# Graph attention layer, then two steps of top-p attention and diffusion

A Trainium2 kernel in Tile, and a series of changes to it. Each change is traced through the code, then its result is given.

The first part is a graph attention layer over 2708 nodes in 22 row tiles. It takes destination columns in chunks of up to four tiles, accumulates each head in a `po` bank, and runs five stages per tile (`turned` to `asked`) from the `later` table. Each of the two steps that follow takes 11 pairs of tiles: `Logits` builds scores, `search` finds a top-p threshold per row, `attended` multiplies the kept weights by `va`, and `mixed` combines the result with two diffused terms. The diffused terms come from `part`, which sums up to four tiles at a time in the PSUM tiles `q0` to `q3`, scales them into `xfb_d`, and is spread through the pair loop as queued closures. Tile derives the waits from the order in which the code traces accesses, and `tc.manual_schedule` keeps that order on PE, ACT, DVE and SP in the step loop.

## The inputs

The reference program's inputs, by name, type and shape:

~~~text
x: float32 [2708, 512]
adj: float32 [2708, 2708]
L0_gnn_W: float32 [8, 512, 64]
L0_gnn_b: float32 [8, 64]
L0_gnn_a_self: float32 [8, 64]
L0_gnn_a_neigh: float32 [8, 64]
L1_gnn_W1: float32 [512, 64]
L1_gnn_W2: float32 [64, 64]
L1_gnn_W3: float32 [512, 64]
L1_gnn_U1: float32 [2, 512, 512]
L1_gnn_U2: float32 [2, 512, 512]
L1_gnn_U3: float32 [2, 512, 512]
L1_gnn_gamma: float32 [512]
L1_gnn_beta: float32 [512]
~~~

## The kernel

This version passes the check below. Parts that the changes do not touch are left out, as marked.

~~~python
import math
from contextlib import ExitStack
import concourse.bass as bass
import concourse.tile as tile
from concourse import mybir
from concourse.masks import make_identity
from concourse._compat import with_exitstack
F32 = mybir.dt.float32
BF16 = mybir.dt.bfloat16
I32 = mybir.dt.int32
U8 = mybir.dt.uint8
F32R = mybir.dt.float32r
AF = mybir.ActivationFunctionType
OP = mybir.AluOpType
AX = mybir.AxisListType
PSUM = bass.MemoryType.PSUM
DRAM = bass.MemoryType.DRAM
PE = mybir.EngineType.PE
ACT = mybir.EngineType.Activation
DVE = mybir.EngineType.DVE
SP = mybir.EngineType.SP
P = 128
LEAKY_ALPHA = 0.2
LN_EPS = 1e-5
P_NUC = 0.9
X_LO = math.exp(-4.0)
X_HI = 1.003
BISECT_STEPS = 28
GUESS = ((0.715, -0.82, 0.4), (0.711, -0.798, 0.392))
ABOUT = (0.88, 1.0, 1.12)
CURVE = 0.4
CAP = 0.06
AIM = (4.0, 8.0)
ROUNDS = (2, 4)
MORE_ROUNDS = 3
NEXT = (8, 16)
TINY = 2.0 ** -80
ROUND = 1.5 * 2.0 ** 23
# ... lines 39 to 58 left out
):
    nc = tc.nc
    N, D = x.shape
    H, _, DH = w_gat.shape
    DA = w1.shape[1]
    STEPS = u1.shape[0]
    assert D == H * DH == 512 and STEPS == 2 and DA == 64
    KD = D // P
    NT = -(-N // P)
    rows = [min(P, N - i * P) for i in range(NT)]
    cols = [slice(i * P, i * P + rows[i]) for i in range(NT)]
    NFULL = N // P
    NCH = -(-N // 512)
    CW = -(-(-(-N // NCH)) // 4) * 4
    chunks = [(c, min(c + CW, N)) for c in range(0, N, CW)]
    TG = 4
    tgroups = [list(range(g, min(g + TG, NT))) for g in range(0, NT, TG)]
    G = 2
    pairs = [list(range(g, min(g + G, NT))) for g in range(0, NT, G)]
    quads = [list(range(g, min(g + 2 * G, NT))) for g in range(0, NT, 2 * G)]
    dram = ctx.enter_context(tc.tile_pool(name="dram", bufs=1, space=DRAM))
    const = ctx.enter_context(tc.tile_pool(name="const", bufs=1))
    xb_d = dram.tile([N, D], F32, name="xb_d")
    va_d = dram.tile([N, D], F32, name="va_d")
    y_d = dram.tile([N, D], F32, name="y_d")
    kq_d = [dram.tile([P, 2, NT * P], F32, name=f"kq_d{s}") for s in range(STEPS)]
    s_d = dram.tile([NT * P, NT * P], F32, name="s_d")
    vhl_d = dram.tile([NT * P, 2, D], F32, name="vhl_d")
    fhl_d = dram.tile([NT * P, 2, D], F32, name="fhl_d")
    bhl_d = dram.tile([NT * P, 2, D], F32, name="bhl_d")
    xfb_d = dram.tile([2, N, D], F32, name="xfb_d")
    xa_d = dram.tile([N, D], F32, name="xa_d")
    en_d = dram.tile([H, N], F32, name="en_d")
    rank_d = dram.tile([NT * P], BF16, name="rank_d")
    ident = const.tile([P, P], F32, name="ident")
    make_identity(nc, ident)
    nhalf = const.tile([P, 1], F32, name="nhalf")
    nc.vector.memset(nhalf, -0.5)
    rsum = const.tile([P, NT], F32, name="rsum")
    csum = const.tile([P, NT], F32, name="csum")
    rinv = const.tile([P, NT], F32, name="rinv")
    cinv = const.tile([P, NT], F32, name="cinv")
    ratio = const.tile([P, NT], F32, name="ratio")
    def row_bcast(ap, n):
        return bass.AP(tensor=ap.tensor, offset=ap.offset, ap=[[0, P], [1, n]])
    def moments(pool, src, pr):
        st = pool.tile([P, 6], F32, name="ln_st")
        mv = pool.tile([P, 2], F32, name="ln_mv")
        rs = pool.tile([P, 1], F32, name="ln_rs")
        nc.vector.bn_stats(st[:pr], src)
        nc.vector.bn_aggr(mv[:pr], st[:pr])
        nc.gpsimd.tensor_scalar(rs[:pr], mv[:pr, 1:2], LN_EPS, None, op0=OP.add)
        nc.gpsimd.tensor_tensor(rs[:pr], rs[:pr], nhalf[:pr], OP.pow)
        return mv[:pr, 0:1], rs[:pr]
    def transposed(pool, psum, src, pr, name):
        pt = psum.tile([P, KD, P], F32, name="t")
        for k in range(KD):
            nc.tensor.transpose(pt[:, k, :pr], src[:pr, k * P:(k + 1) * P], ident[:pr, :pr])
        dst = pool.tile([P, KD, P], F32, name=name)
        nc.scalar.copy(dst[:, :, :pr], pt[:, :, :pr])
        return dst
    kw = const.tile([P, KD, 2 * DA], F32, name="kw")
    def project(pool, pk, v_t, t, s):
        pr = rows[t]
        for k in range(KD):
            nc.tensor.matmul(pk[:, :pr], lhsT=kw[:, k, :], rhs=v_t[:, k, :pr], start=(k == 0), stop=(k == KD - 1))
        big = pool.tile([P, P], F32, name="kq_b")
        hl = pool.tile([P, 2, P], F32, name="kq_hl")
        if pr < P:
            nc.gpsimd.memset(hl, 0.0)
        nc.scalar.copy(hl[:, 1, :pr], pk[:, :pr])
        nc.scalar.mul(big[:, :pr], pk[:, :pr], 4097.0)
        high, x = hl[:, 0, :pr], hl[:, 1, :pr]
        nc.gpsimd.tensor_tensor(high, big[:, :pr], x, op=OP.subtract)
        nc.gpsimd.tensor_tensor(high, big[:, :pr], high, op=OP.subtract)
        nc.gpsimd.tensor_tensor(x, x, high, op=OP.subtract)
        nc.gpsimd.dma_start(out=kq_d[s][:, :, t * P:(t + 1) * P], in_=hl)
    def split_rows(pool, eng, x, t, to):
        pr = rows[t]
        hl = pool.tile([P, 2, D], F32, name="split_hl")
        if pr < P:
            nc.gpsimd.memset(hl, 0.0)
        nc.vector.tensor_scalar(hl[:pr, 0].bitcast(I32), x.bitcast(I32), -4096, None, op0=OP.bitwise_and)
        eng.tensor_tensor(hl[:pr, 1], x, hl[:pr, 0], op=OP.subtract)
        nc.gpsimd.dma_start(out=to[t * P:(t + 1) * P], in_=hl)
    C = 1.0 - LEAKY_ALPHA
    DV = DH + 1
    HG = 4
    hgroups = [list(range(g, min(g + HG, H))) for g in range(0, H, HG)]
    NB = -(-NT // TG)
# ... lines 149 to 152 left out
    with ExitStack() as l0:
        big = l0.enter_context(tc.tile_pool(name="l0", bufs=1))
        fw = big.tile([P, NT, H, DV], F32, name="fw")
        kk = big.tile([P, NT, H], F32, name="kk")
        b_b = big.tile([P, D], F32, name="b_b")
        fsum = big.tile([P, D], F32, name="fsum")
        lone = big.tile([P, NT], F32, name="lone")
        lone_n = big.tile([P, NT], F32, name="lone_n")
        cpart = big.tile([P, NT, len(tchunks)], F32, name="cpart")
        nc.sync.dma_start(out=b_b, in_=row_bcast(b_gat, D))
        beta_b = big.tile([P, D], F32, name="beta_b")
        nc.sync.dma_start(out=beta_b, in_=row_bcast(beta, D))
        with tc.tile_pool(name="l0w", bufs=1) as wp, tc.tile_pool(name="l0p", bufs=2) as pp, \
                tc.tile_pool(name="l0ps", bufs=2, space=PSUM) as ps:
            def cleared(t):
                pr = rows[t]
                xt = pp.tile([P, D], F32, name="xt", bufs=3)
                nc.sync.dma_start(out=xt[:pr], in_=x[cols[t], :])
                h = pp.tile([P, D], F32, name="h", bufs=3)
                mean, rs = moments(pp, xt[:pr], pr)
                nc.vector.tensor_scalar(h[:pr], xt[:pr], mean, rs, op0=OP.subtract, op1=OP.mult)
                nc.gpsimd.tensor_scalar(h[:pr], h[:pr], 0.0, None, op0=OP.max)
                return h
            hts = [cleared(t) for t in range(min(2, NT))]
            w_sb = wp.tile([P, KD, D], F32, name="w_sb")
# ... lines 178 to 182 left out
            wa = wp.tile([P, KD, 2 * H], F32, name="wa")
            for i, vec in enumerate((a_self, a_neigh)):
                v_b = pp.tile([P, D], F32, name="v_b")
                nc.sync.dma_start(out=v_b, in_=row_bcast(vec, D))
                for k in range(KD):
                    prod = pp.tile([P, D], F32, name="prod")
# ... lines 189 to 193 left out
            w1_sb = wp.tile([P, KD, DA], F32, name="w1_sb")
            w2_sb = wp.tile([DA, DA], F32, name="w2_sb")
            w1_t = wp.tile([DA, KD, P], F32, name="w1_t")
            nc.sync.dma_start(out=w1_sb, in_=w1.rearrange("(k p) a -> p k a", p=P))
            nc.sync.dma_start(out=w2_sb, in_=w2)
            pw_t = ps.tile([P, KD, P], F32, name="tp")[:DA]
# ... lines 200 to 202 left out
            pw = ps.tile([P, D], F32, name="pf")[:, :KD * DA].rearrange("p (k a) -> p k a", k=KD)
# ... lines 204 to 206 left out
            hs = wp.tile([P, KD, NT], F32, name="hs")
            for t in range(NT):
                pr = rows[t]
                h = hts[t]
                pt = ps.tile([P, KD, P], F32, name="tp")
                h_t = pp.tile([P, KD, P], F32, name="h_t")
# ... lines 213 to 219 left out
                pf = ps.tile([P, D], F32, name="pf")
                pe = ps.tile([P, 2 * H], F32, name="pe")
# ... lines 222 to 229 left out
                if t % TG == 0:
                    es = pp.tile([P, TG, H], F32, name="es")
# ... lines 232 to 234 left out
                if t % TG == TG - 1 or t == NT - 1:
                    pr_t = ps.tile([TG * H, P], F32, name="pr_t")
                    nc.tensor.transpose(pr_t, es.rearrange("p t h -> p (t h)"), ident)
                    r_t = pp.tile([TG * H, P], F32, name="r_t")
# ... lines 239 to 245 left out
            hsum = wp.tile([P, KD], F32, name="hsum")
            nc.vector.tensor_reduce(hsum, hs, axis=AX.X, op=OP.add)
            psum_f = ps.tile([P, D], F32, name="pf")
            for k in range(KD):
                hsum_b = pp.tile([P, P], F32, name="hsum_b")
# ... lines 251 to 254 left out
        adjp = l0.enter_context(tc.tile_pool(name="l0adj", bufs=2))
        rbp = l0.enter_context(tc.tile_pool(name="l0r", bufs=2))
        tp = l0.enter_context(tc.tile_pool(name="l0t", bufs=10))
        work = l0.enter_context(tc.tile_pool(name="l0work", bufs=2))
        small = l0.enter_context(tc.tile_pool(name="l0small", bufs=3))
        halves = l0.enter_context(tc.tile_pool(name="l0halves", bufs=1))
        ps_o = l0.enter_context(tc.tile_pool(name="l0pso", bufs=6, space=PSUM))
        ps_t = l0.enter_context(tc.tile_pool(name="l0pst", bufs=1, space=PSUM))
        def row_sums(t):
            pr = rows[t]
            arow = adjp.tile([P, N], F32, name="arow", bufs=1)
            nc.sync.dma_start(out=arow[:pr], in_=adj[cols[t], :])
            nc.scalar.activation(arow[:pr], arow[:pr], AF.Copy, accum_out=rsum[:pr, t:t + 1])
            nc.gpsimd.tensor_scalar(lone[:pr, t:t + 1], rsum[:pr, t:t + 1], 0.0, None, op0=OP.is_equal)
            nc.gpsimd.tensor_scalar(lone_n[:pr, t:t + 1], lone[:pr, t:t + 1], float(N), None, op0=OP.mult)
        def shares(grp, n0, cw):
            r_b = rbp.tile([P, HG, 512], F32, name="r_b")
            nc.sync.dma_start(
                out=r_b[:, :len(grp), :cw],
                in_=bass.AP(tensor=en_d.tensor, offset=en_d.offset + grp[0] * N + n0,
                            ap=[[0, P], [N, len(grp)], [1, cw]]))
            return r_b
        def finished(t, o_t, c0, bank):
# ... lines 278 to 280 left out
            def turned():
                xt = work.tile([P, D], F32, name="xt0", bufs=3)
                nc.sync.dma_start(out=xt[:pr], in_=x[cols[t], :])
                held.append(xt)
                for g, grp in enumerate(hgroups):
                    pn = bank(g)
                    pns.append(pn[:, :HG * DV].rearrange("p (h d) -> p h d", h=HG))
                    for i, hd in enumerate(grp):
                        nc.tensor.transpose(pns[g][:pr, i, :], o_t[:, hd, c0:c0 + pr], ident[:DV, :DV])
            def shared():
                den = small.tile([P, H], F32, name="den")
                rden = small.tile([P, H], F32, name="rden")
                o = work.tile([P, D], F32, name="o", bufs=3)
                held.append(o)
                o3 = o.rearrange("p (h d) -> p h d", h=H)
                for pn, grp in zip(pns, hgroups):
                    nc.vector.tensor_scalar(den[:pr, grp[0]:grp[-1] + 1], pn[:pr, :, DH],
                                            lone_n[:pr, t:t + 1], None, op0=OP.add)
                nc.vector.reciprocal(rden[:pr], den[:pr])
                for pn, grp in zip(pns, hgroups):
                    s = slice(grp[0], grp[-1] + 1)
                    nc.vector.scalar_tensor_tensor(o3[:pr, s, :], f3[:pr, s, :], lone[:pr, t:t + 1],
                                                   pn[:pr, :, :DH], op0=OP.mult, op1=OP.add)
                nc.gpsimd.tensor_mul(o3[:pr], o3[:pr], rden[:pr].unsqueeze(2).to_broadcast([pr, H, DH]))
                nc.gpsimd.tensor_add(o[:pr], o[:pr], b_b[:pr])
            def normed():
                xt, o = held
                nc.vector.scalar_tensor_tensor(o[:pr], o[:pr], 0.0, xt[:pr], op0=OP.max, op1=OP.add)
                held.extend(moments(small, o[:pr], pr))
                nc.gpsimd.tensor_add(xt[:pr], o[:pr], beta_b[:pr])
                nc.gpsimd.dma_start(out=xb_d[cols[t], :], in_=xt[:pr])
            def cleared():
                _, o, mean, rs = held
                v = work.tile([P, D], F32, name="v", bufs=3)
                held.append(v)
                nc.vector.tensor_scalar(o[:pr], o[:pr], mean, rs, op0=OP.subtract, op1=OP.mult)
                nc.scalar.activation(v[:pr], o[:pr], AF.Relu)
                nc.gpsimd.dma_start(out=va_d[cols[t], :], in_=v[:pr])
            def asked():
                v = held[4]
                pt = bank(0).rearrange("p (k d) -> p k d", k=KD)
                for k in range(KD):
                    nc.tensor.transpose(pt[:, k, :pr], v[:pr, k * P:(k + 1) * P], ident[:pr, :pr])
                v_t = work.tile([P, KD, P], F32, name="v_t", bufs=2)
                nc.scalar.copy(v_t[:, :, :pr], pt[:, :, :pr])
                split_rows(halves, nc.gpsimd, v[:pr], t, vhl_d)
                project(halves, bank(1), v_t, t, 0)
            return [turned, shared, normed, cleared, asked]
        later = {}
        for ci, tiles in enumerate(tchunks):
# ... lines 331 to 334 left out
            for t in range(NT):
                pr = rows[t]
                a_c.append(adjp.tile([P, 512], F32, name="a_c", bufs=NT + 2))
                nc.sync.dma_start(out=a_c[t][:pr, :cw], in_=adj_t[cols[t], n0:n1])
                s_c = small.tile([P, 512], F32R, name="s_c", bufs=4)
                wide = len(tiles) * P
                if pr < P or cw < wide:
                    nc.gpsimd.memset(s_c.bitcast(F32), 0.0)
                nc.scalar.activation(s_c[:pr, :cw], a_c[t][:pr, :cw], AF.Copy,
                                     accum_out=cpart[:pr, t, ci:ci + 1])
                if t in tiles:
                    d = slice(t * P - n0, t * P - n0 + pr)
                    nc.gpsimd.tensor_tensor(s_c[:pr, d], s_c[:pr, d].bitcast(F32), ident[:pr, :pr], op=OP.add)
                nc.sync.dma_start(out=s_d[t * P:(t + 1) * P, n0:n0 + wide], in_=s_c[:, :wide].bitcast(F32))
            for t in tiles:
                row_sums(t)
            r_bs += [shares(grp, n0, cw) for grp in hgroups[1:]]
            o_t = work.tile([DV, H, 512], F32, name="o_t", bufs=1)
            for grp, r_b in zip(hgroups, r_bs):
                po = [ps_o.tile([P, 512], F32, name="po")[:DV] for _ in grp]
                for t in range(NT):
                    pr = rows[t]
                    for i, hd in enumerate(grp):
                        e = tp.tile([P, 512], F32, name="e")
                        nc.vector.scalar_tensor_tensor(e[:pr, :cw], r_b[:pr, i, :cw], kk[:pr, t, hd:hd + 1],
                                                       a_c[t][:pr, :cw], op0=OP.max, op1=OP.mult)
                        nc.tensor.matmul(po[i][:, :cw], lhsT=fw[:pr, t, hd, :], rhs=e[:pr, :cw],
                                         start=(t == 0), stop=(t == NT - 1))
                    for stage in later.pop(t, ()):
                        stage()
                for i, hd in enumerate(grp):
                    nc.scalar.copy(o_t[:, hd, :cw], po[i][:, :cw])
            final = ci == len(tchunks) - 1
            for i, t in enumerate(tiles):
                if final:
                    bank = lambda g: ps_o.tile([P, 512], F32, name="po")
                else:
                    bank = lambda g: ps_t.tile([P, 512], F32, name=f"pn{g}")
                for n, stage in enumerate(finished(t, o_t, t * P - n0, bank)):
                    later.setdefault(n if final else i * 5 + n, []).append(stage)
        for n in sorted(later):
            for stage in later[n]:
# ... lines 377 to 389 left out
    sides = const.tile([P, 2, G], F32, name="sides")
    nc.vector.memset(sides[:, 0], 0.0)
    nc.vector.memset(sides[:, 1], 1.0)
    powers = const.tile([P, STEPS, 2, G], F32, name="powers")
# ... lines 394 to 396 left out
    weights = const.tile([P, G + 1], F32, name="weights")
    for i in range(G + 1):
        nc.vector.memset(weights[:, i:i + 1], float(1 << i))
    NA = len(ABOUT)
    down = const.tile([P, 1], F32, name="down")
    below_d = const.tile([P, P], BF16, name="below_d")
    with tc.tile_pool(name="ramps", bufs=1) as pool:
        ones = pool.tile([P, P], F32, name="ones")
        across = pool.tile([P, P], F32, name="across")
# ... lines 406 to 409 left out
    class Logits:
        def __init__(self, pools, s, grp, keys, rank):
            self.pools, self.s, self.grp, self.keys, self.rank = pools, s, grp, keys, rank
            self.p = []
        def queries(self):
            _, small, _ = self.pools
            self.q = []
            for t in self.grp:
                q = small.tile([P, 2, P], F32R, name="q_t", bufs=2 * G)
                for i in range(2):
                    nc.sync.dma_start(out=q[i * DA:(i + 1) * DA].bitcast(F32),
                                      in_=kq_d[self.s][DA:, :, t * P:(t + 1) * P])
                self.q.append(q)
        def products(self):
            wide, small, ps_l = self.pools
            for q, t in zip(self.q, self.grp):
                pr = rows[t]
                p = wide.tile([P, N], F32, name="p", bufs=4)
                for c0, c1 in chunks:
                    pl = ps_l.tile([P, 512], F32, name="t")
                    for i in range(2):
                        nc.tensor.matmul(pl[:, :c1 - c0], lhsT=q[:, i], rhs=self.keys[:, c0:c1],
                                         start=(i == 0), stop=(i == 1))
                    nc.scalar.copy(p[:pr, c0:c1], pl[:pr, :c1 - c0])
                self.p.append(p)
        def exp(self, looks=True):
# ... lines 436 to 438 left out
            self.tot = small.tile([P, G], F32, name="tot")
            self.half = small.tile([P, G], F32, name="half")
            self.pts = small.tile([P, NA, 3, G], F32, name="pts")
            self.th = small.tile([P, NA, G], F32, name="th_a")
            self.thr, self.top, self.cap = (small.tile([P, G], F32, name=n) for n in ("thr", "top", "cap"))
            self.nth = small.tile([P, NA, G], F32, name="nth", bufs=1)
            self.above = small.tile([P, NA, G], F32, name="above", bufs=1)
            self.signs = small.tile([P, NA, G], F32, name="signs", bufs=1)
# ... lines 447 to 450 left out
            nmx = small.tile([P, 2, G], F32, name="nmx1")
# ... lines 452 to 454 left out
            def over(i, func, **kw):
                pr = rows[self.grp[i]]
                junk = small.tile([P, N], U8, name="junk_a", bufs=1)
                nc.scalar.activation(junk[:pr], self.p[i][:pr], func, **kw)
            def root(i, pr):
                nc.scalar.mul(nmx[:pr, 1, i:i + 1], nmx[:pr, 0, i:i + 1], 0.5)
                over(i, AF.Exp, scale=0.5, bias=nmx[:pr, 1, i:i + 1], accum_out=self.half[:pr, i:i + 1])
            def full(i, pr):
                nc.scalar.activation(self.p[i][:pr], self.p[i][:pr], AF.Exp, bias=nmx[:pr, 0, i:i + 1],
                                     accum_out=self.tot[:pr, i:i + 1])
            def points():
                x0 = small.tile([P, 2, G], F32, name="x0")
# ... lines 467 to 478 left out
            def masses():
                gp.tensor_scalar(self.signs, self.signs, 0.5, 0.5 * N, op0=OP.mult, op1=OP.add)
                gp.tensor_tensor(self.signs, self.signs, self.th, op=OP.mult)
                gp.tensor_tensor(self.pts[:, :, 2], self.signs, self.above, op=OP.add)
# ... lines 483 to 490 left out
                            def look(i=i, j=j, pr=rows[t], func=func, to=to):
                                over(i, func, bias=self.nth[:pr, j, i:i + 1], accum_out=to[:pr, j, i:i + 1])
# ... lines 493 to 495 left out
    def search(lg, looked, early, late):
# ... lines 497 to 500 left out
        junk = wide.tile([P, -(-N // 4) * 2], F32, name="junk", bufs=1)
        junk_b = junk.bitcast(BF16)[:, :N]
        keep = [wide.tile([P, N], F32, name="keep") for _ in tiles]
        def vec(name, *shape, dtype=F32):
            return small.tile([P, *shape, G], dtype, name=name, bufs=1)
# ... lines 506 to 511 left out
        def aim(dst, th):
            v.scalar_tensor_tensor(dst, th, AIM[s], lg.cap, op0=OP.mult, op1=OP.min)
            v.scalar_tensor_tensor(dst, tot, 1.0 - P_NUC + CURVE, dst, op0=OP.mult, op1=OP.add)
            v.reciprocal(dst, dst)
        def mass(i, pr, th, dst):
            v.scalar_tensor_tensor(junk_b[:pr], ps_[i][:pr], th, ps_[i][:pr],
                                   op0=OP.is_ge, op1=OP.mult, accum_out=dst)
# ... lines 519 to 542 left out
        fr = vec("fr")
        def rounds(n, aim_at=None):
            for it in range(n):
                v.tensor_tensor(d, ends[:, 1, 0:2], ends[:, 0, 0:2], op=OP.subtract)
# ... lines 547 to 579 left out
        def choose():
            v.tensor_tensor(low, ends[:, 0, 2], thr, op=OP.is_lt)
            v.tensor_copy(kept[:, 0], ends[:, 1, 0])
            v.tensor_copy(kept[:, 1], ends[:, 1, 2])
            v.copy_predicated(kept[:, 0], low, ends[:, 0, 0])
            v.copy_predicated(kept[:, 1], low, ends[:, 0, 2])
            v.tensor_mul(th, kept[:, 0], kept[:, 0])
            v.tensor_mul(th, th, th)
        choose()
        vn = small.tile([P, G, nx], F32, name="vn", bufs=1)
        sn = small.tile([P, G, nx], F32, name="sn", bufs=1)
        left = vec("left")
        eighth = small.tile([P, G, nx // 8], F32, name="eighth", bufs=1)
        cut = vec("cut")
        den = small.tile([P, G], F32, name="den1")
# ... lines 595 to 599 left out
        flag = small.tile([P, 32], F32, name="flag", bufs=1)
        flag_t = small.tile([P, 32], F32, name="flag_t", bufs=1)
        code = small.tile([P, 1], F32, name="code", bufs=1)
        code_i = small.tile([P, 1], I32, name="code_i", bufs=1)
# ... lines 604 to 607 left out
        def kept_from(i, pr):
            v.scalar_tensor_tensor(keep[i][:pr], ps_[i][:pr], cut[:pr, i:i + 1], ps_[i][:pr],
                                   op0=OP.is_ge, op1=OP.mult, accum_out=den[:pr, i:i + 1])
        def kept_ranked(i, pr):
            v.tensor_scalar(junk_b[:pr], lg.rank[:pr], room[:pr, i:i + 1], TINY, op0=OP.is_ge, op1=OP.mult)
            v.scalar_tensor_tensor(junk_b[:pr], ps_[i][:pr], cut[:pr, i:i + 1], junk_b[:pr],
                                   op0=OP.subtract, op1=OP.is_ge)
            v.scalar_tensor_tensor(keep[i][:pr], junk_b[:pr], 1.0, ps_[i][:pr],
                                   op0=OP.mult, op1=OP.mult, accum_out=den[:pr, i:i + 1])
# ... lines 617 to 666 left out
        def finish(go):
# ... lines 668 to 679 left out
            rest = small.tile([P, G, nx], F32, name="rest", bufs=1)
# ... lines 681 to 730 left out
        def branch(go):
# ... lines 732 to 741 left out
            v.scalar_tensor_tensor(flag_t[0:1, 0:G + 1], flag_t[0:1, 0:G + 1], 1.0, weights[0:1], op0=OP.mult,
                                   op1=OP.mult, accum_out=code[0:1])
            v.tensor_scalar(code_i[0:1], code[0:1], float(1 << G), None, op0=OP.min)
            what = nc.values_load(code_i[0:1, 0:1], engines=[DVE], min_val=0, max_val=1 << G,
                                  skip_runtime_bounds_check_because="at most 1 << G")
            for arm in tc.Switch({DVE: what}, (1 << G) + 1):
                if 0 < arm < 1 << G:
                    ties([x for x in tiles if arm >> x[0] & 1])
                elif arm == 1 << G and go == 0:
                    rounds(MORE_ROUNDS)
                    choose()
                    finish(1)
                elif arm == 1 << G and go == 1:
                    v.copy_predicated(th, short, vn[:, :, nx - 1])
                    v.copy_predicated(kept[:, 1], short, den)
                    finish(2)
                elif arm == 1 << G:
                    bisect()
        late()
        finish(0)
        rden = small.tile([P, G], F32, name="rden1")
        v.reciprocal(rden, den)
        return keep, rden
    for s in range(STEPS):
        last = s == STEPS - 1
        with ExitStack() as st:
            big = st.enter_context(tc.tile_pool(name=f"s{s}big", bufs=1))
            wide = st.enter_context(tc.tile_pool(name=f"s{s}wide", bufs=2))
            sp = st.enter_context(tc.tile_pool(name=f"s{s}sp", bufs=4 if last else 3))
            work = st.enter_context(tc.tile_pool(name=f"s{s}work", bufs=2))
            up = st.enter_context(tc.tile_pool(name=f"s{s}u", bufs=4))
            parts = None if last else st.enter_context(tc.tile_pool(name=f"s{s}parts", bufs=2))
            small = st.enter_context(tc.tile_pool(name=f"s{s}small", bufs=2))
            ps_t = st.enter_context(tc.tile_pool(name=f"s{s}pst", bufs=2, space=PSUM))
            ps_a = st.enter_context(tc.tile_pool(name=f"s{s}psa", bufs=2, space=PSUM))
            ps_s = st.enter_context(tc.tile_pool(name=f"s{s}pss", bufs=1, space=PSUM))
            va = big.tile([P, NT, D], F32, name="va")
            keys = big.tile([P, N], F32R, name="keys")
            h = (NT - NT % G - G) * P
            for c in (slice(0, h), slice(h, N)):
                for i in range(2):
                    nc.sync.dma_start(out=keys[i * DA:(i + 1) * DA, c].bitcast(F32), in_=kq_d[s][:DA, i, c])
            rank = big.tile([P, N], BF16, name="rank") if last else None
            def values():
                for t in range(NT):
                    nc.sync.dma_start(out=va[:rows[t], t, :], in_=(xa_d if last else va_d)[cols[t], :])
            if last:
                g_b = big.tile([P, D], F32, name="g_b")
                nc.sync.dma_start(out=g_b, in_=row_bcast(gamma, D))
            def part(half, b):
                if b // 2 >= len(quads):
                    return []
                quad = quads[b // 2]
                first = b % 2 == 0
                w = len(quad) * P
                hl_d = (fhl_d if first else bhl_d) if last else vhl_d
                cs = range(NT) if last else range(0, NT // 2) if first else range(NT // 2, NT)
                steps = []
                def product(c):
                    if c == 0:
                        half[:] = [ps_s.tile([P, D], F32, name=f"q{i}") for i in range(len(quad))]
                    hl = sp.tile([P, 2, D], F32R, name="hl", bufs=3)
                    nc.sync.dma_start(out=hl.bitcast(F32), in_=hl_d[c * P:(c + 1) * P])
                    s_r = sp.tile([P, 2 * G * P], F32R, name="s_r")
                    nc.sync.dma_start(out=s_r[:, :w].bitcast(F32),
                                      in_=s_d[c * P:(c + 1) * P, quad[0] * P:quad[0] * P + w])
                    for j in range(len(quad)):
                        for h in range(2):
                            nc.tensor.matmul(half[j], lhsT=s_r[:, j * P:(j + 1) * P], rhs=hl[:, h],
                                             start=(c == 0 and h == 0), stop=(c == NT - 1 and h == 1))
                def scaled(t, ps, i, inv, to):
                    pr = rows[t]
                    x = work.tile([P, D], F32, name="xe")
                    nc.scalar.activation(x[:pr], ps[:pr], AF.Copy, scale=inv[:pr, t:t + 1])
                    nc.gpsimd.dma_start(out=xfb_d[i, cols[t], :], in_=x[:pr])
                    if not last:
                        split_rows(parts, nc.vector, x[:pr], t, to)
                steps += [lambda c=c: product(c) for c in cs]
                if last or not first:
                    for j, t in enumerate(quad):
                        if first or not last:
                            steps.append(lambda j=j, t=t: scaled(t, half[j], 0, rinv, fhl_d))
                        if not first:
                            steps.append(lambda j=j, t=t: scaled(t, half[j], 1, cinv, bhl_d))
                return steps
            def paced(steps, n):
                for step in steps[:n]:
                    step()
                del steps[:n]
            def diffused(grp):
                out_ = []
                for i in range(2):
                    for t in grp:
                        x = work.tile([P, D], F32, name=f"x{i}")
                        nc.sync.dma_start(out=x[:rows[t]], in_=xfb_d[i, cols[t], :])
                        out_.append(x)
                return out_[:len(grp)], out_[len(grp):]
            def attended(grp, keep, rden, fills, others, then):
                def turned(i, t, cs):
                    pr = rows[t]
                    pt = ps_t.tile([P, TG, P], F32, name="t")
                    at = work.tile([P, TG, P], F32, name="at")
                    for j, c in enumerate(cs):
                        nc.tensor.transpose(pt[:rows[c], j, :pr], keep[i][:pr, cols[c]], ident[:pr, :pr])
                    full = sum(rows[c] == P for c in cs)
                    for r, j0, j1 in ((P, 0, full), (rows[cs[-1]], full, len(cs))):
                        if j0 < j1:
                            nc.scalar.copy(at[:r, j0:j1, :pr], pt[:r, j0:j1, :pr])
                    return at
                steps = [(i, t, cs) for i, t in enumerate(grp) for cs in tgroups]
                at = turned(*steps[0])
                xa = []
                total = len(others)
                for n, (i, t, cs) in enumerate(steps):
                    pr = rows[t]
                    nxt = turned(*steps[n + 1]) if n + 1 < len(steps) else then()
                    if n >= 3:
                        paced(fills, 1 + i if last else 1 if n > 8 else 2)
                    if cs[0] == 0:
                        pa = ps_a.tile([P, D], F32, name="a")
                    for j, c in enumerate(cs):
                        nc.tensor.matmul(pa[:pr], lhsT=at[:rows[c], j, :pr], rhs=va[:rows[c], c, :],
                                         start=(c == 0), stop=(c == NT - 1))
                    if not last:
                        paced(others, 1 + i)
                    elif i or len(grp) == 1:
                        paced(others, (total + 10) // 13)
                    if cs[-1] == NT - 1:
                        xa.append(work.tile([P, D], F32, name="xa"))
                        nc.scalar.activation(xa[i][:pr], pa[:pr], AF.Copy, scale=rden[:pr, i:i + 1])
                        if not last:
                            nc.gpsimd.dma_start(out=xa_d[cols[t], :], in_=xa[i][:pr])
                    at = nxt
                return xa, at
            def turned_rows(grp, v):
                return [transposed(up, ps_t, v[i], rows[t], "v_t") for i, t in enumerate(grp)]
            def mixed(grp, v_t, xb, xa, others, fills):
                pz = [ps_a.tile([P, D], F32, name="a") for _ in grp]
                for n, u in enumerate((u1, u2, u3)):
                    nxt = turned_rows(grp, (xb, xa)[n]) if n < 2 else None
                    for k in range(KD):
                        u_k = up.tile([P, D], F32, name="u_k", bufs=4 if last else 3)
                        nc.sync.dma_start(out=u_k, in_=u[s, k * P:(k + 1) * P, :])
                        for i, t in enumerate(grp):
                            nc.tensor.matmul(pz[i][:rows[t]], lhsT=v_t[i][:, k, :rows[t]], rhs=u_k,
                                             start=(n == 0 and k == 0), stop=(n == 2 and k == KD - 1))
                        paced(others, 1)
                        if n < 2 and k < 3:
                            paced(fills, 1)
                    if n == 2 and not last:
                        for i, t in enumerate(grp):
                            project(small, ps_t.tile([P, 512], F32, name="t"), v_t[i], t, s + 1)
                    v_t = nxt
                out_ = []
                for i, t in enumerate(grp):
                    pr = rows[t]
                    y = work.tile([P, D], F32, name="yo")
                    nc.scalar.copy(y[:pr], pz[i][:pr])
                    z = work.tile([P, D], F32, name="xw", bufs=2) if last else va[:, t, :]
                    if last:
                        nc.sync.dma_start(out=z[:pr], in_=y_d[cols[t], :])
                    nc.gpsimd.tensor_tensor(y[:pr], y[:pr], z[:pr], op=OP.add)
                    if not last:
                        nc.gpsimd.dma_start(out=y_d[cols[t], :], in_=y[:pr])
                    out_.append((t, y))
                return out_
            def normed(t, y):
                pr = rows[t]
                mean, rs = moments(small, y[:pr], pr)
                xb = work.tile([P, D], F32, name="xw", bufs=2)
                nc.sync.dma_start(out=xb[:pr], in_=xb_d[cols[t], :])
                def rest():
                    nc.vector.scalar_tensor_tensor(y[:pr], y[:pr], mean, g_b[:pr], op0=OP.subtract, op1=OP.mult)
                    nc.vector.scalar_tensor_tensor(y[:pr], y[:pr], rs, xb[:pr], op0=OP.mult, op1=OP.add)
                    nc.gpsimd.dma_start(out=out[cols[t], :], in_=y[:pr])
                return rest
            def ranks():
                same = wide.tile([P, N], F32, name="keep")
                mask = wide.tile([P, N], F32, name="keep").bitcast(BF16)[:, :(NT + 1) * P]
                junk = wide.tile([P, -(-N // 4) * 2], F32, name="junk", bufs=1).bitcast(BF16)[:, :N]
                own = small.tile([P, NT], F32, name="own", bufs=1)
                rk = small.tile([P, NT], F32, name="rk", bufs=1)
                ramp = sp.tile([P, 2 * G * P], F32R, name="s_r")[:, :P]
# ... lines 925 to 927 left out
                for c0, c1 in chunks:
                    pl = ps_t.tile([P, 512], F32, name="t")
                    nc.tensor.matmul(pl[:, :c1 - c0], lhsT=ramp, rhs=keys[:, c0:c1], start=True, stop=True)
                    nc.scalar.copy(same[:, c0:c1], pl[:, :c1 - c0])
                for cs in tgroups:
                    pt = ps_t.tile([P, TG, P], F32, name="t")
# ... lines 934 to 939 left out
                def counted(ts):
                    for t in ts:
                        pr = rows[t]
                        w = t * P + pr
                        o = (NT - t) * P
                        nc.vector.scalar_tensor_tensor(junk[:pr, :w], same[:pr, :w], own[:pr, t:t + 1],
                                                       mask[:pr, o:o + w], op0=OP.is_equal, op1=OP.mult,
                                                       accum_out=rk[:pr, t:t + 1])
                def spread():
                    pt = ps_t.tile([P, TG, P], F32, name="t")
                    nc.tensor.transpose(pt[:NT, 0], rk, ident)
                    rk_t = small.tile([NT, P], BF16, name="rk_t", bufs=1)
                    nc.scalar.copy(rk_t, pt[:NT, 0])
                    nc.sync.dma_start(out=rank_d.rearrange("(t p) -> t p", p=P), in_=rk_t)
                    nc.sync.dma_start(out=rank, in_=row_bcast(rank_d, N))
# ... lines 955 to 958 left out
            NP = len(pairs)
            with tc.manual_schedule(engines={PE, ACT, DVE, SP}):
                counted, spread = ranks() if last else (None, None)
                lg = [Logits(pools, s, grp, keys, rank) for grp in pairs[:1]]
                lg[0].queries()
                lg[0].products()
                steps = lg[0].exp(looks=False)
                if last:
                    counted()
                for step in steps:
                    step()
                half = []
                lg += [Logits(pools, s, grp, keys, rank) for grp in pairs[1:2]]
                lg[1].queries()
                for step in part(half, 0):
                    step()
                values()
                done = []
                ready = None
                looks, left = [], []
                for g in range(-1, NP):
                    fills = []
                    if g + 2 < NP:
                        lg[g + 2].products()
                    paced(looks, len(looks))
                    if g + 3 < NP:
                        lg.append(Logits(pools, s, pairs[g + 3], keys, rank))
                        lg[g + 3].queries()
                    norms = [normed(t, y) for t, y in done] if last else []
                    done = []
                    rows_in = []
                    if g >= 0:
                        left.append(lambda g=g: rows_in.extend(diffused(pairs[g])))
                    others = left + part(half, g + 2)
                    left = []
                    def early(g=g):
                        if g + 2 < NP:
                            fills.extend(lg[g + 2].exp())
                        return lambda: [rest() for rest in norms]
                    def late(g=g):
                        if g >= 0:
                            keep, rden = ready
                            if g:
                                paced(others, 1)
                            xa, v_t = attended(pairs[g], keep, rden, fills, others, lambda: turned_rows(pairs[g], rows_in[0]))
                            done.extend(mixed(pairs[g], v_t, rows_in[1], xa, others, fills))
                            paced(others, len(others))
                            paced(fills, len(fills))
                            return
                        if last:
                            spread()
                        paced(fills, 5 + G * NA)
                        paced(others, NT if last else NT - NT // 2)
                        looks.extend(fills)
                        left.extend(others)
                    if g + 1 < NP:
                        ready = search(lg[g + 1], g >= 0, early, late)
                    else:
                        for rest in norms:
                            rest()
                        late()
                if last:
                    for rest in [normed(t, y) for t, y in done]:
                        rest()
_INS = ['x', 'adj', 'adj_t', 'L0_gnn_W', 'L0_gnn_b', 'L0_gnn_a_self', 'L0_gnn_a_neigh',
        'L1_gnn_W1', 'L1_gnn_W2', 'L1_gnn_W3', 'L1_gnn_U1', 'L1_gnn_U2', 'L1_gnn_U3',
        'L1_gnn_gamma', 'L1_gnn_beta']
_OUTS = [((2708, 512), 'float32')]
def kernel(**inputs):
# ... lines 1028 to 1031 left out
    from concourse.bass_utils import run_bass_kernel_spmd as _run
    nc = _bacc.Bacc("TRN2", target_bir_lowering=False, num_devices=1)
    arrays, args = {}, []
    for name in _INS:
        a = _np.asarray(inputs['adj']).T if name == 'adj_t' else inputs[name]
        a = _np.ascontiguousarray(a)
        arrays[f"in_{name}_dram"] = a
        args.append(nc.dram_tensor(f"in_{name}_dram", a.shape, _mybir.dt.from_np(a.dtype), kind="ExternalInput").ap())
    for i, (shape, dtype) in enumerate(_OUTS):
        dt = _mybir.dt.from_np(_np.dtype(dtype))
        args.append(nc.dram_tensor(f"out_{i}_dram", shape, dt, kind="ExternalOutput").ap())
# ... lines 1043 to 1048 left out
~~~

## The check

Each version is built for the chip and then run in the instruction-level simulator with its race detector on. The run must end, and the outputs must be finite and agree with the reference within bounds. A version can fail by a data race (a PSUM bank conflict among them), a semaphore race, a deadlock, NaN or inf, wrong values, a read of memory that it has not written, or a refusal by the build. The simulator fills memory that was never written with NaN and refuses most reads of bytes that still belong to an earlier tile. Tile gives a tile its slot at its first write; tiles of one tag take their slots in the order in which the code first writes them, while other ready work may be reordered; a deadlock over slots is found when the kernel is built.

## Change 1, to the kernel above

~~~diff
--- before.py
+++ after.py
@@ -311,20 +311,20 @@
                 nc.gpsimd.dma_start(out=xb_d[cols[t], :], in_=xt[:pr])
             def cleared():
                 _, o, mean, rs = held
-                v = work.tile([P, D], F32, name="v", bufs=3)
+                v = work.tile([P, D], F32, name="v")
                 held.append(v)
                 nc.vector.tensor_scalar(o[:pr], o[:pr], mean, rs, op0=OP.subtract, op1=OP.mult)
                 nc.scalar.activation(v[:pr], o[:pr], AF.Relu)
                 nc.gpsimd.dma_start(out=va_d[cols[t], :], in_=v[:pr])
             def asked():
                 v = held[4]
-                pt = bank(0).rearrange("p (k d) -> p k d", k=KD)
+                pt = ps_t.tile([P, 512], F32, name="pn0").rearrange("p (k d) -> p k d", k=KD)
                 for k in range(KD):
                     nc.tensor.transpose(pt[:, k, :pr], v[:pr, k * P:(k + 1) * P], ident[:pr, :pr])
-                v_t = work.tile([P, KD, P], F32, name="v_t", bufs=2)
+                v_t = work.tile([P, KD, P], F32, name="v_t", bufs=1)
                 nc.scalar.copy(v_t[:, :, :pr], pt[:, :, :pr])
                 split_rows(halves, nc.gpsimd, v[:pr], t, vhl_d)
-                project(halves, bank(1), v_t, t, 0)
+                project(halves, ps_t.tile([P, 512], F32, name="pn1"), v_t, t, 0)
             return [turned, shared, normed, cleared, asked]
         later = {}
         for ci, tiles in enumerate(tchunks):
@@ -351,7 +351,7 @@
             r_bs += [shares(grp, n0, cw) for grp in hgroups[1:]]
             o_t = work.tile([DV, H, 512], F32, name="o_t", bufs=1)
             for grp, r_b in zip(hgroups, r_bs):
-                po = [ps_o.tile([P, 512], F32, name="po")[:DV] for _ in grp]
+                po = [ps_o.tile([DV, 512], F32, name="po") for _ in grp]
                 for t in range(NT):
                     pr = rows[t]
                     for i, hd in enumerate(grp):
~~~

The change gives `v` two slots and `v_t` one, makes `asked` always take `pn0` and `pn1` from `ps_t` instead of calling `bank`, and allocates `po` at `DV` partitions in the head loop. Two things are to be checked: whether the single slots of `pn0`, `pn1` and `v_t` are released between successive `asked` stages, and whether two `v` slots cover every tile between `cleared` and `asked` in the last chunk.

In `asked` four transposes write `pn0`, and `nc.scalar.copy(v_t[:, :, :pr], pt[:, :, :pr])` is its only reader. The four matmuls in `project` read `v_t` and write `pn1`, which one ACT copy and one ACT multiply read. These readers need only this tile's data, the single slots of `v_t` and `pn1`, and the single slots of `halves`, which their own GpSimd ops and DMAs empty. None waits on a later `asked`, so each slot is released before the next first write. The banks add up to six `po` plus `pn0` and `pn1`, the eight of the Trainium skill's "PSUM — Partial Sum Buffer"; a `po` of `DV` partitions still takes one bank.

In the last chunk the key is `n`, so every `cleared` is traced before any `asked`. A third `v` would wait for the first. That tile's readers are its `va_d` DMA, its transposes and `split_rows`. Besides its own `v` these need the `pn0` slot and a slot of `halves`, which the first `asked` of the chunk takes before the others. The printed `tc.manual_schedule` covers only the step loop, so these ready instructions may go ahead of the waiting Relu. Two slots turn over without a circle.

Verdict: it passes the check.

Result: the version passed the check.

## Change 2, to the kernel above

~~~diff
--- before.py
+++ after.py
@@ -986,9 +986,6 @@
                         lg[g + 3].queries()
                     norms = [normed(t, y) for t, y in done] if last else []
                     done = []
-                    rows_in = []
-                    if g >= 0:
-                        left.append(lambda g=g: rows_in.extend(diffused(pairs[g])))
                     others = left + part(half, g + 2)
                     left = []
                     def early(g=g):
@@ -998,10 +995,9 @@
                     def late(g=g):
                         if g >= 0:
                             keep, rden = ready
-                            if g:
-                                paced(others, 1)
-                            xa, v_t = attended(pairs[g], keep, rden, fills, others, lambda: turned_rows(pairs[g], rows_in[0]))
-                            done.extend(mixed(pairs[g], v_t, rows_in[1], xa, others, fills))
+                            xf, xb = diffused(pairs[g])
+                            xa, v_t = attended(pairs[g], keep, rden, fills, others, lambda: turned_rows(pairs[g], xf))
+                            done.extend(mixed(pairs[g], v_t, xb, xa, others, fills))
                             paced(others, len(others))
                             paced(fills, len(fills))
                             return
~~~

The change removes `rows_in` and its queued step, and instead calls `diffused` in `late` just before `attended`, while `left` still carries steps from the first pass. Two things are to be checked: whether the new pacing of `others` lets `q0` to `q3` be drained before the next quad writes them, and whether the `scaled` steps that fill the `xfb_d` rows of `pairs[g]` precede that `diffused` call.

In the first step, pass -1 takes `part(half, 1)`: 11 products and 8 `scaled` steps. Its `late` runs `paced(others, NT - NT // 2)`, which is 11, and moves the 8 `scaled` steps to `left`. Pass 0 forms `others` from these 8 followed by the 11 products of quad 1. `paced` takes from the front, so every `half[j]` of quad 0 is read before `product(0)` replaces the list. `q0` to `q3` are drained in time.

In pass 0, `late` now reaches `xf, xb = diffused(pairs[g])` before `attended`, and only `attended` begins to take steps from `others`. The first load into `x0` reads rows 0 to 127 of `xfb_d[0]`, while all 8 `scaled` steps are still queued. No traced instruction has written those rows, so there is no write to wait for, and the load brings in 128 by 512 NaN.

The second step has a like fault: 4 `scaled` steps for `xfb_d[1]` remain queued, so pair 0 would read the first step's rows. It comes later in the program.

Verdict: it produces NaN or inf.

Result: the version produced NaN or inf.

~~~text
NonfiniteError: xfb_d_69 has 65536 nan elements, 100%
~~~

## Change 3, to the kernel above

~~~diff
--- before.py
+++ after.py
@@ -762,26 +762,28 @@
         rden = small.tile([P, G], F32, name="rden1")
         v.reciprocal(rden, den)
         return keep, rden
+    big = ctx.enter_context(tc.tile_pool(name="big", bufs=1))
+    va = big.tile([P, NT, D], F32, name="va")
+    keys = big.tile([P, N], F32R, name="keys")
     for s in range(STEPS):
         last = s == STEPS - 1
         with ExitStack() as st:
-            big = st.enter_context(tc.tile_pool(name=f"s{s}big", bufs=1))
-            wide = st.enter_context(tc.tile_pool(name=f"s{s}wide", bufs=2))
-            sp = st.enter_context(tc.tile_pool(name=f"s{s}sp", bufs=4 if last else 3))
-            work = st.enter_context(tc.tile_pool(name=f"s{s}work", bufs=2))
-            up = st.enter_context(tc.tile_pool(name=f"s{s}u", bufs=4))
-            parts = None if last else st.enter_context(tc.tile_pool(name=f"s{s}parts", bufs=2))
-            small = st.enter_context(tc.tile_pool(name=f"s{s}small", bufs=2))
-            ps_t = st.enter_context(tc.tile_pool(name=f"s{s}pst", bufs=2, space=PSUM))
-            ps_a = st.enter_context(tc.tile_pool(name=f"s{s}psa", bufs=2, space=PSUM))
-            ps_s = st.enter_context(tc.tile_pool(name=f"s{s}pss", bufs=1, space=PSUM))
-            va = big.tile([P, NT, D], F32, name="va")
-            keys = big.tile([P, N], F32R, name="keys")
+            wide = st.enter_context(tc.tile_pool(name=f"s{s}wide", bufs=2, reuse_waits="tile"))
+            sp = st.enter_context(tc.tile_pool(name=f"s{s}sp", bufs=4 if last else 3, reuse_waits="tile"))
+            work = st.enter_context(tc.tile_pool(name=f"s{s}work", bufs=2, reuse_waits="tile"))
+            up = st.enter_context(tc.tile_pool(name=f"s{s}u", bufs=4, reuse_waits="tile"))
+            parts = None if last else st.enter_context(tc.tile_pool(name=f"s{s}parts", bufs=2, reuse_waits="tile"))
+            small = st.enter_context(tc.tile_pool(name=f"s{s}small", bufs=2, reuse_waits="tile"))
+            ps_t = st.enter_context(tc.tile_pool(name=f"s{s}pst", bufs=2, space=PSUM, reuse_waits="tile"))
+            ps_a = st.enter_context(tc.tile_pool(name=f"s{s}psa", bufs=2, space=PSUM, reuse_waits="tile"))
+            ps_s = st.enter_context(tc.tile_pool(name=f"s{s}pss", bufs=1, space=PSUM, reuse_waits="tile"))
             h = (NT - NT % G - G) * P
             for c in (slice(0, h), slice(h, N)):
                 for i in range(2):
                     nc.sync.dma_start(out=keys[i * DA:(i + 1) * DA, c].bitcast(F32), in_=kq_d[s][:DA, i, c])
-            rank = big.tile([P, N], BF16, name="rank") if last else None
+            if last:
+                also = st.enter_context(tc.tile_pool(name="s1also", bufs=1))
+            rank = also.tile([P, N], BF16, name="rank") if last else None
             def values():
                 for t in range(NT):
                     nc.sync.dma_start(out=va[:rows[t], t, :], in_=(xa_d if last else va_d)[cols[t], :])
@@ -794,12 +796,12 @@
                 quad = quads[b // 2]
                 first = b % 2 == 0
                 w = len(quad) * P
+                if last or first:
+                    half[:] = [ps_s.tile([P, D], F32, name=f"q{i}") for i in range(len(quad))]
                 hl_d = (fhl_d if first else bhl_d) if last else vhl_d
                 cs = range(NT) if last else range(0, NT // 2) if first else range(NT // 2, NT)
                 steps = []
                 def product(c):
-                    if c == 0:
-                        half[:] = [ps_s.tile([P, D], F32, name=f"q{i}") for i in range(len(quad))]
                     hl = sp.tile([P, 2, D], F32R, name="hl", bufs=3)
                     nc.sync.dma_start(out=hl.bitcast(F32), in_=hl_d[c * P:(c + 1) * P])
                     s_r = sp.tile([P, 2 * G * P], F32R, name="s_r")
@@ -875,10 +877,14 @@
                 return xa, at
             def turned_rows(grp, v):
                 return [transposed(up, ps_t, v[i], rows[t], "v_t") for i, t in enumerate(grp)]
-            def mixed(grp, v_t, xb, xa, others, fills):
+            def mixed(grp, v_t, xf, xb, xa, others, fills, final=False):
                 pz = [ps_a.tile([P, D], F32, name="a") for _ in grp]
-                for n, u in enumerate((u1, u2, u3)):
-                    nxt = turned_rows(grp, (xb, xa)[n]) if n < 2 else None
+                if final:
+                    v_t = turned_rows(grp, xa)
+                    for i, t in enumerate(grp):
+                        project(small, ps_t.tile([P, 512], F32, name="t"), v_t[i], t, s + 1)
+                for n, u in enumerate((u3, u1, u2) if final else (u1, u2, u3)):
+                    nxt = turned_rows(grp, ((xf, xb) if final else (xb, xa))[n]) if n < 2 else None
                     for k in range(KD):
                         u_k = up.tile([P, D], F32, name="u_k", bufs=4 if last else 3)
                         nc.sync.dma_start(out=u_k, in_=u[s, k * P:(k + 1) * P, :])
@@ -888,7 +894,7 @@
                         paced(others, 1)
                         if n < 2 and k < 3:
                             paced(fills, 1)
-                    if n == 2 and not last:
+                    if n == 2 and not last and not final:
                         for i, t in enumerate(grp):
                             project(small, ps_t.tile([P, 512], F32, name="t"), v_t[i], t, s + 1)
                     v_t = nxt
@@ -1000,8 +1006,10 @@
                             keep, rden = ready
                             if g:
                                 paced(others, 1)
-                            xa, v_t = attended(pairs[g], keep, rden, fills, others, lambda: turned_rows(pairs[g], rows_in[0]))
-                            done.extend(mixed(pairs[g], v_t, rows_in[1], xa, others, fills))
+                            final = g == NP - 1 and not last
+                            xa, v_t = attended(pairs[g], keep, rden, fills, others,
+                                               lambda: None if final else turned_rows(pairs[g], rows_in[0]))
+                            done.extend(mixed(pairs[g], v_t, *rows_in, xa, others, fills, final))
                             paced(others, len(others))
                             paced(fills, len(fills))
                             return
~~~

The change shares `va` and `keys` across steps, sets `reuse_waits="tile"` on the step pools, allocates `half` when `part` is called, and reorders the last pair's products in `mixed`. Two things are to be checked: whether each `scaled` step still finds its own quad's tiles in `half` when it runs, and whether the second step's loads into `va` and `keys` follow all readers in the first.

The queued closures are `lambda j=j, t=t: scaled(t, half[j], 0, rinv, fhl_d)` and its twin for `cinv`, so `half[j]` is looked up when the step runs. In the first step, `late` of pass -1 runs 11 of the 19 steps of `part(half, 1)` and leaves quad 0's 8 `scaled` steps in `left`. Pass 0 evaluates `others = left + part(half, g + 2)`. That call has b = 2, so `first` holds and `half[:]` is replaced by quad 1's tiles at once.

`attended` then takes the first queued step, which reads `half[0]`: quad 1's `q0`. The `product(0)` that would write it stands behind 8 `scaled` steps and the `diffused` step. `q0` has one slot, and its bytes still belong to quad 0's tile, so the ACT read in `scaled` touches a tile that nothing has written and is refused.

The shared tiles hold. All first-step matmuls on `keys` and `va`, and the `z` reads in `mixed`, are traced before the second step's loads into the same tiles, so Tile makes those loads wait.

Verdict: it reads memory that it has not written, or goes out of bounds.

Result: the version read memory that it had not written, or went out of bounds.

~~~text
RuntimeError: Attempt to read data for psum tensor q0_7816 (id: 252) accessed memory that's potentially conflicting with
  - q0_6664 (line 800, id: 224)
~~~

## Change 4, to the kernel above

~~~diff
--- before.py
+++ after.py
@@ -998,10 +998,9 @@
                     def late(g=g):
                         if g >= 0:
                             keep, rden = ready
-                            if g:
-                                paced(others, 1)
-                            xa, v_t = attended(pairs[g], keep, rden, fills, others, lambda: turned_rows(pairs[g], rows_in[0]))
-                            done.extend(mixed(pairs[g], v_t, rows_in[1], xa, others, fills))
+                            xf, xb = diffused(pairs[g])
+                            xa, v_t = attended(pairs[g], keep, rden, fills, others, lambda: turned_rows(pairs[g], xf))
+                            done.extend(mixed(pairs[g], v_t, xb, xa, others, fills))
                             paced(others, len(others))
                             paced(fills, len(fills))
                             return
~~~

The change makes `late` call `diffused` itself before `attended` and use that result, while the queued step that fills `rows_in` through a second `diffused` call stays in `others`. Two things are to be checked: whether the `xfb_d` rows of `pairs[g]` are written before the direct `diffused` call reads them, and whether the two slots each of `x0` and `x1` can serve both calls without blocking the SP queue.

`late` of pass -1 leaves 8 `scaled` steps, and pass 0 appends the `rows_in` step and 11 products. The direct `diffused(pairs[g])` is traced before any of these, so it reads `xfb_d` rows that no instruction has written. That fault needs a run to show; a deadlock over slots is found at build.

The direct call fills both `x0` slots. They are released by the transposes in `turned_rows(pairs[g], xf)`, which `then()` issues at n = 11, the last of 12 steps in `attended`. Meanwhile `paced(others, 1 + i)` takes one step at each of n = 0 to 5 and two at n = 6, which uses up the 8 `scaled` steps. At n = 7 it takes the `rows_in` step and `product(0)`.

SP keeps code order, so the third `x0` load waits there for a slot. The `hl` and `s_r` loads of `product(0)` stand behind it. PE keeps code order too: the matmuls of `product(0)` wait for those loads, and the transposes of `xf` stand behind the matmuls. Without them no `x0` slot is freed, and the circle is closed.

Verdict: it deadlocks.

Result: the version deadlocked.

~~~text
DeadlockException: Deadlock detected!
Tile x0_8112 (needed by I-8113, InstDMACopy from kernel.py::836) is waiting for a slot of tag 'x0' (without tag= or offset=, a tile's tag is its name) of pool 's0work' (bufs=2); all of that tag's slots are held by x0_7919, x0_7921.
Tile keep_7818 (needed by I-8439, InstTensorScalarPtr from kernel.py::672) is waiting for a slot of tag 'keep' (without tag= or offset=, a tile's tag is its name) of pool 's0wide' (bufs=2); all of that tag's slots are held by keep_6880, keep_7817.
If the tiles on a line above must be live at the same time, raise bufs= for their tag or give some of them another tag.
  line 1042, in kernel: with _tile.TileContext(nc) as tc:
~~~
